# A change to a kernel

A Trainium2 kernel in raw Bass. Each change is traced through the code before it is run; then its result is given, and at the end why.

## The inputs

From the reference program:

~~~python
kernel_name = 'mk_flamingo_gated_d4_seqx_r8_a62a6b'
~~~

The reference program's inputs, by name, type and shape:

~~~text
x: float32 [32, 64, 128]
ctx_1024: float32 [32, 64, 128]
fside_BxS_0: float32 [32, 64]
mask_BxS2_bk0: bool [32, 64]
g_xattn: float32 [4]
g_ffn: float32 [4]
L0_xattn_Wk_w: float32 [128, 128]
L0_xattn_Wk_b: float32 [128]
L0_xattn_Wv_w: float32 [128, 128]
L0_xattn_Wv_b: float32 [128]
L0_ffn_router_w: float32 [8, 128]
L0_ffn_w1: float32 [8, 128, 512]
L0_ffn_w2: float32 [8, 512, 128]
L1_xattn_qn_w: float32 [128]
L1_xattn_qn_b: float32 [128]
L1_xattn_cn_w: float32 [128]
L1_xattn_cn_b: float32 [128]
L1_xattn_Wq: float32 [128, 128]
L1_xattn_bq: float32 [128]
L1_xattn_Wk: float32 [128, 128]
L1_xattn_bk: float32 [128]
L1_xattn_Wv: float32 [128, 128]
L1_xattn_bv: float32 [128]
L1_xattn_Wo: float32 [128, 128]
L1_xattn_bo: float32 [128]
L1_ffn_wg: float32 [128, 8]
L1_ffn_w1: float32 [8, 128, 512]
L1_ffn_w2: float32 [8, 512, 128]
L2_xattn_tab_g: float32 [128]
L2_xattn_tab_b: float32 [128]
L2_xattn_vid_g: float32 [128]
L2_xattn_vid_b: float32 [128]
L2_xattn_Wq: float32 [128, 768]
L2_xattn_Wk: float32 [128, 768]
L2_xattn_Wv: float32 [128, 768]
L2_xattn_q_g: float32 [768]
L2_xattn_q_b: float32 [768]
L2_xattn_k_g: float32 [768]
L2_xattn_k_b: float32 [768]
L2_xattn_Wo: float32 [768, 128]
L2_xattn_bo: float32 [128]
L2_ffn_weight: float32 [128, 128]
L3_xattn_W_gate: float32 [128, 128]
L3_xattn_b_gate: float32 [128]
L3_xattn_W_lin: float32 [256, 128]
L3_xattn_b_lin: float32 [128]
L3_ffn_ln1_scale: float32 [128]
L3_ffn_ln1_shift: float32 [128]
L3_ffn_wq: float32 [128, 128]
L3_ffn_wk: float32 [128, 128]
L3_ffn_wv: float32 [128, 128]
L3_ffn_wo: float32 [128, 128]
L3_ffn_bo: float32 [128]
L3_ffn_ln2_scale: float32 [128]
L3_ffn_ln2_shift: float32 [128]
L3_ffn_gate_w: float32 [128, 8]
L3_ffn_w1: float32 [8, 128, 256]
L3_ffn_w2: float32 [8, 128, 256]
L3_ffn_w3: float32 [8, 256, 128]
~~~

## The kernel

This version passes the check below. Parts that the changes do not touch are left out, as marked.

~~~python
from contextlib import ExitStack
import numpy as np
import concourse.bass as bass
from concourse import mybir
F32 = mybir.dt.float32
BF16 = mybir.dt.bfloat16
I32 = mybir.dt.int32
U32 = mybir.dt.uint32
U8 = mybir.dt.uint8
ALU = mybir.AluOpType
ACT = mybir.ActivationFunctionType
AX = mybir.AxisListType
P = 128
C = 128
B, SEQ = 32, 64
TOK = B * SEQ
NT = TOK // P
# ... lines 18 to 30 left out
LN_EPS = 1e-5
# ... lines 32 to 37 left out
COL = {n: i for i, n in enumerate(COLS)}
ROWV = ["bv0", "bv1", "bo1", "bo2", "b_gate", "b_lin", "bo3"]
ROW = {n: i for i, n in enumerate(ROWV)}
SQ = ["wq0", "wv0", "wq1", "wk1", "wv1", "wo1", "w_gate", "w_lin_r", "w_lin_h", "wq3", "wk3", "wv3", "wo3", "w_bitT"]
SQI = {n: i for i, n in enumerate(SQ)}
FIRST_LOADS, REST_LOADS = 7, 5
N_PHASES = 8
class Ring:
    def __init__(self, n, lag, body=2):
        self.n, self.lag, self.body = n, lag, body
    def run(self, eng, stages):
        body = self.body
        first = -(-(self.lag + 2) // body) * body
        last = self.n - self.n % body
        def step(i, par):
            for stage, lag in stages:
                t = i - lag
                if isinstance(i, int) and not 0 <= t < self.n:
                    continue
                stage(t, (par - lag) % body)
        for i in range(min(first, self.n + self.lag)):
            step(i, i % body)
        if last > first:
            with eng.Fori(first // body, last // body) as several:
                for par in range(body):
                    step(several * body + par, par)
        for i in range(max(first, last), self.n + self.lag):
            step(i, i % body)
def upto(v, most):
    return min(v, most) if isinstance(v, int) else v
def build(nc, io):
    with ExitStack() as ctx:
        def sb(name, shape, dt=F32):
            return ctx.enter_context(nc.sbuf_tensor(name, shape, dt))
# ... lines 72 to 74 left out
        def sem(name):
            if name not in sems:
                sems[name] = ctx.enter_context(nc.semaphore(name))
            return sems[name]
        x = sb("x", [P, NT, C])
        y3 = sb("y3", [P, NT, C])
        hn = sb("hn", [P, NT, C])
        ctxn = sb("ctxn", [P, NT, C])
# ... lines 83 to 94 left out
        w2 = [sb(f"w2_{n}", [P, NE * HJ * C]) for n in range(2)]
# ... lines 96 to 109 left out
        before = sb("before", [P, P])
        powm = sb("powm", [P, NT])
# ... lines 112 to 116 left out
        spare = sb("spare", [P, TOP2_BLOCKS])
        runmask = sb("runmask", [P, NE, NT])
        tokid = sb("tokid", [P, NT])
        st = sb("st", [P, NT, 6])
        st_a = sb("st_a", [P, NT])
        st_b = sb("st_b", [P, NT])
        st_c = sb("st_c", [P, NT])
        mean = sb("mean", [P, NT])
# ... lines 125 to 131 stand in the diff
        hT = two("hT", [P, P])
        cT = two("cT", [P, P])
        QT = two("QT", [P, P])
        Kb = two("Kb", [P, HPG, P])
        Vb = two("Vb", [P, GROUPS * PAIR, 4, 2, HD])
        headsum = sb("headsum", [P, 2, 2, 2, HD])
        Pr = two("Pr", [P, HEADS * SEQ])
        PT = two("PT", [P, HEADS * SEQ])
# ... lines 140 to 143 left out
        kn = [y3[:, :, :].rearrange("p t c -> p (t c)")[:, u * INNER:(u + 1) * INNER] for u in range(2)]
# ... lines 145 to 189 left out
        xb = [QT2[u % 2][:, (0, 3 * C)[u // 2]:(C, 4 * C)[u // 2]] for u in range(4)]
        xbT = [QT2[u][:, C:2 * C] for u in range(2)]
# ... lines 192 to 194 left out
        yb = [QT2[u % 2][:, (2 * C, 4 * C)[u // 2]:(3 * C, 5 * C)[u // 2]] for u in range(4)]
        hc = OT
        rows_h = nc.dram_tensor("rows_h", (TOK, C), F32).ap()
        rows_tok = nc.dram_tensor("rows_tok", (2 * TOK + ROWS, C), F32).ap()
        bank = ctx.enter_context(nc.psum_tensor("bank", [P, 8, 512], F32))
        flat = bank[:, :, :].rearrange("p b n -> p (b n)")
        block = ctx.enter_context(nc.Block())
# ... lines 202 to 205 left out
        def row(name):
            return rows[0:1, ROW[name], :]
        def tile(buf, t):
            return buf[:, bass.ds(t, 1), :].rearrange("p a c -> p (a c)")
        def at(buf, t):
            return buf[:, bass.ds(t, 1)]
        def toks(buf, t):
            return buf[:, bass.ds(t * P, P)]
# ... lines 214 to 227 stand in the diff
        MOE = ["f0", "f1", "m3"]
        ROUTE = {"f0": 0, "f1": NT, "m3": 2 * NT}
        NBLK = {"f0": TOP2_BLOCKS, "f1": TOP1_BLOCKS, "m3": TOP2_BLOCKS}
        BB = {"f0": 0, "f1": TOP2_BLOCKS, "m3": TOP2_BLOCKS + TOP1_BLOCKS}
        KTOP = {"f0": 2, "f1": 1, "m3": 2}
        SC = {"f0": 0, "f1": 2, "m3": 3}
        HT_READER = {"x2": ("q2_done", 0), }
        HT_READER.update({n: ("v_done", c) for n, c in ATT.items()})
        HT_READER.update({n: ("lg_done", c) for n, c in ROUTE.items()})
        PH = ["x0", "f0", "x1", "f1", "x2", "f2", "x3", "a3", "m3"]
        PHI = {n: i for i, n in enumerate(PH)}
        def phases():
            return PH[:N_PHASES + 1] if N_PHASES >= 8 else PH[:N_PHASES]
        def phase_start(eng, name):
            if PHI[name]:
                eng.wait_ge(sem("phase_done"), PHI[name])
            if name == "f0":
                eng.wait_ge(sem("pool_ready"), 2)
                eng.wait_ge(sem("rest_in"), 16 * REST_LOADS)
        def second_rows(name):
            return ctxn if name == "m3" else y3
# ... lines 249 to 253 left out
        xl3 = Ring(NT, 5, 4)
        bit = Ring(NT, 3)
# ... lines 256 to 274 left out
        def _(sp):
            xv = io["x"].rearrange("(t p) c -> p t c", p=P)
            for q in range(4):
                ts = slice(q * NT // 4, (q + 1) * NT // 4)
                sp.dma_start(x[:, ts, :], xv[:, ts, :]).then_inc(sem(f"x_in{q}"), 16)
# ... lines 280 to 287 left out
            sp.dma_start(ctxn[:, :, :], io["ctx"].rearrange("(t p) c -> p t c", p=P)).then_inc(sem("ctx_in"), 16)
# ... lines 289 to 296 left out
            def expert_weights(k):
# ... lines 298 to 304 left out
                for e in range(NE):
                    sp.dma_start(w2[k][:, e * n * C:(e + 1) * n * C].rearrange("p (j c) -> p j c", c=C),
# ... lines 307 to 309 left out
            for name in phases():
# ... lines 311 to 317 left out
                tiles = 4
                for q in range(NT // tiles):
                    for j in range(KTOP[name]):
                        r = slice(j * TOK + q * tiles * P, j * TOK + (q + 1) * tiles * P)
                        into = hn if j == 0 else second_rows(name)
                        sp.dma_start(into[:, q * tiles:(q + 1) * tiles, :],
                                     rows_tok[r, :].rearrange("(t p) c -> p t c", p=P)).then_inc(sem(f"gathered{q}"), 16)
                if name == "f0":
                    sp.wait_ge(sem("phase_done"), PHI[name] + 1)
                    expert_weights(2)
            sp.wait_ge(sem("phase_done"), len(phases()))
# ... lines 329 to 331 left out
        def _(pool):
            g = nc.gpsimd
            chain = [0]
            def link(ins):
                chain[0] += 1
                ins.then_inc(sem("pool_chain"), 1)
                pool.wait_ge(sem("pool_chain"), chain[0])
# ... lines 339 to 344 left out
            link(g.memset(powm[:, :], -0.5))
# ... lines 346 to 359 left out
            def later_constants():
# ... lines 361 to 372 left out
                count_up(rowid1[:, :], slot[:, 0:1], [[0, 1]], 1, 1)
                count_up(tileid[:, 0, :], slot[:, :], [[1, NT]], 0, 0)
                count_up(tileid[:, 1, :], slot[:, :], [[1, NT]], NT, 0)
                count_up(iotab[:, :], slot_src[:, :].bitcast(I32), [[1, TOP2_BLOCKS]], 0, 0)
                count_up(spare[:, :], slot_src[:, :].bitcast(I32), [[P, TOP2_BLOCKS]], 2 * TOK, 1)
                count_up(iotap[:, :], KT2[0][:, 0:P].bitcast(I32), [[1, P]], 0, 0)
                link(g.memset(runmask[:, :, :], 1.0))
                link(g.memset(runmask[:, :, 0:1], 0.0))
# ... lines 381 to 396 stand in the diff
                        after(pool, sem("v_done"), ATT[name] + t - 1)
                        g.tensor_copy(cT[u][:, :], toks(ctxT, t)).then_inc(sem("cT_ready"), 1)
                    att.run(pool, [(stage, 0)])
                    later_constants()
                if name == "x2":
                    def pow_rows(mv, rr, var, ready):
                        def stage(t, u):
                            pool.wait_ge(sem(var), t + 1)
                            g.tensor_tensor(rr[u][:, :], mv[u][:, 1:2], powm[:, 0:1], ALU.pow).then_inc(sem(ready + "_c"), 1)
# ... lines 406 to 420 left out
                    att2.run(pool, [(pow_rows(qmv, qr, "qvar", "qr_ready"), 1), (pow_rows(kmv, kr, "kvar", "kr_ready"), 1),
                                    (stage_keys, 0), (stage_values, 2), (pnorm, 3)])
                if name == "x3":
                    def keep_ctx(t, u):
                        after(pool, sem("r3_done"), t - 1)
                        g.tensor_copy(cT[u % 2][:, :], tile(ctxn, t)).then_inc(sem("cs3_ready"), 1)
                    def keep_h(t, u):
                        pool.wait_ge(sem("hs_ready"), TB[name] + t + 1)
                        g.tensor_copy(tile(y3, t), hs[u % 2][:, :]).then_inc(sem("hs_kept"), 1)
                    xl3.run(pool, [(keep_h, 0), (keep_ctx, 2)])
                if name in MOE:
# ... lines 432 to 434 left out
                    pre.run(pool, [(keep_h, 0)])
                    pool.wait_ge(sem("slots_ready"), MOE.index(name) + 1)
                    pool.wait_ge(sem("rows_stored"), 16 * (MOE.index(name) + 1))
                    nb, base = NBLK[name], BB[name]
                    ahead = 6
                    for i in range(nb + ahead):
                        if i < nb:
                            after(pool, sem("xbT1"), base + i - 3)
                            g.indirect_dma_start(xb[i % 4], None, rows_h[:, :],
                                                 bass.IndirectOffsetOnAxis(ap=slot_src[:, i:i + 1], axis=0)) \
                                .then_inc(sem(f"xb_in{i % 4}"), 16)
                        if i >= ahead:
                            b = i - ahead
# ... lines 448 to 453 stand in the diff
            act.wait_ge(sem("first_in"), 16 * FIRST_LOADS)
            a.activation(gates[:, :], gates_raw[:, :], ACT.Tanh).then_inc(sem("gates_ready"), 1)
            def evac_hT(name, region, w=None, b=None):
                def stage(t, u):
                    act.wait_ge(sem("t1_done"), TB[name] + t + 1)
                    after(act, sem(HT_READER[name][0]), HT_READER[name][1] + t - 1)
                    if w:
                        ins = a.activation(hT[u][:, :], region, ACT.Identity, bias=col(b), scale=col(w))
# ... lines 462 to 471 left out
            for name in phases():
                phase_start(act, name)
                if name in ATT:
                    base = ATT[name]
                    affine = {"x0": (None, None), "x1": ("qn_w1", "qn_b1"), "a3": ("ln1_w", "ln1_b")}[name]
                    bias_q = {"x0": "bq0", "x1": "bq1", "a3": None}[name]
# ... lines 478 to 493 left out
                    own_ctx = [(stage_ctx("cn_w1", "cn_b1", "v_done", base), 0)] if name == "x1" else []
                    att.run(act, [(evac_PT, 3), (evac_Q, 1), (expo, 2), (evac_hT(name, TO_ps, *affine), 0)] + own_ctx)
                if name == "x2":
# ... lines 497 to 502 left out
                    def scaled_rows(dst, done, gain, shift, ready):
                        def stage(t, u):
                            act.wait_ge(sem(done), t + 1)
# ... lines 506 to 511 left out
                    def norm_rows(dst, src, rr, mv, ready, done, used):
                        def stage(t, u):
                            act.wait_ge(sem(ready), t + 1)
                            after(act, sem(used), t - 1)
                            a.activation(dst[u].rearrange("p (k n) -> p k n", k=2), src, ACT.Identity,
                                         bias=mv[u][:, 0:1], scale=rr[u][:, 0:1]).then_inc(sem(done), 1)
# ... lines 518 to 531 left out
                    att2.run(act, [(scaled_rows(KT2, "ktr2", "kg", "kb", "KT2_first"), 2),
# ... lines 533 to 536 left out
                if name == "f2":
# ... lines 538 to 541 left out
                    bit.run(act, [(evac_bT, 1)])
                if name == "x3":
                    def expo(t, u):
                        act.wait_ge(sem("m3_ready"), 2 * (t + 1))
                        after(act, sem("pt3_done"), t - 1)
                        for b in range(PAIR):
                            half = slice(b * SEQ, (b + 1) * SEQ)
# ... lines 549 to 562 left out
                    def tanh_l(t, u):
                        act.wait_ge(sem("l3_done"), t + 1)
                        after(act, sem("x3_upd"), t - 1)
# ... lines 566 to 570 left out
                    xl3.run(act, [(evac_PT3, 2), (expo, 1), (evac_rT, 3), (sig, 1), (evac_h, 0), (tanh_l, 4)])
                if name in MOE:
                    affine = ("ln2_w", "ln2_b") if name == "m3" else (None, None)
                    n = MOE.index(name)
# ... lines 575 to 577 left out
                    pre.run(act, [(evac_hT(name, TO_ps, *affine), 0)] + [(evac_z, 3)] * (name == "f0"))
                    act.wait_ge(sem("gate_in"), n + 1)
                    if name == "f1":
# ... lines 581 to 589 left out
                    def evac_xbT(b, u):
                        act.wait_ge(sem("xbT1"), base + b + 1)
                        after(act, sem("h_done"), base + b - 1)
                        if name == "m3":
# ... lines 594 to 597 left out
                    def hidden(b, u):
                        act.wait_ge(sem("h_done"), base + b + 1)
                        if name == "m3":
                            after(act, sem("g3_prod"), b - 1)
                            a.activation(G[u % 2][:, 0:HID3], bank[:, u % 2, 0:HID3], ACT.Silu).then_inc(sem("g_act"), 1)
                        else:
                            after(act, sem("gtr_done"), base + b - 1)
                            fn = ACT.Gelu if name == "f0" else ACT.Relu
                            a.activation(G[u % 2][:, :], bank[:, u % 2, :], fn).then_inc(sem("g_act"), 1)
                    def evac_y(b, u):
                        act.wait_ge(sem("yps_done"), base + b + 1)
                        after(act, sem(f"yb_out{u}"), 4 * (base + b - u))
                        a.activation(yb[u], bank[:, 4 + u % 2, 0:C], ACT.Copy).then_inc(sem("yb_ready"), 1)
                    late = blocks_lag(name)
                    Ring(nb, late, 4).run(act, [(evac_xbT, 0), (hidden, 1), (evac_y, late)])
        @block.tensor
        def _(pe):
# ... lines 615 to 617 left out
            def t1(name, region):
                def stage(t, u):
# ... lines 620 to 623 left out
                    if name == "x2":
# ... lines 625 to 627 left out
            for name in phases():
                phase_start(pe, name)
                if name in ATT:
                    base = ATT[name]
                    wq, wk, wv = {"x0": ("wq0", "wv0", "wv0"), "x1": ("wq1", "wk1", "wv1"), "a3": ("wq3", "wk3", "wv3")}[name]
                    def qkv(t, u):
                        src = hT if name == "a3" else cT
                        pe.wait_ge(sem("hT_ready"), TB[name] + t + 1)
                        mm(Q_ps, sq(wq), hT[u][:, :], start=True, stop=True)
                        if name != "a3":
                            pe.wait_ge(sem("cT_ready"), base + t + 1)
                        mm(K_ps, sq(wk), src[u][:, :], start=True, stop=True)
                        for b in range(PAIR):
                            for half in range(2):
                                v_out = V_ps[half * SEQ:(half + 1) * SEQ, :].rearrange("p (m b f) -> p b m f", b=PAIR, m=GROUPS)
                                ins = mm(v_out[:, b, :, :],
                                         src[u][:, b * SEQ:(b + 1) * SEQ], sq(wv), start=True, stop=True)
                        ins.then_inc(sem("v_done"), 1)
                    def scores(g):
                        def stage(t, u):
# ... lines 648 to 651 left out
                            if name == "x1":
# ... lines 653 to 655 left out
                            if name == "a3":
# ... lines 657 to 659 left out
                            rows32 = slice(32 * g, 32 * g + 32)
                            for b in range(PAIR):
                                half = slice(b * SEQ, (b + 1) * SEQ)
                                ins = mm(S_att[half, g, :], QT[u][rows32, half], Kb[u][rows32, :, half],
                                         start=name == "x0", stop=True, skip_group_check=name != "x0")
# ... lines 665 to 678 left out
                    def values(t, u):
# ... lines 680 to 682 left out
                        for r in range(2):
                            for m in range(GROUPS):
                                f32 = slice(32 * m, 32 * m + 32)
# ... lines 686 to 688 left out
                        for b in range(PAIR):
                            for r in range(2):
                                for m in range(GROUPS):
                                    f32 = slice(32 * m, 32 * m + 32)
# ... lines 693 to 697 left out
                    def project(t, u):
                        pe.wait_ge(sem("O_ready"), base + t + 1)
                        if name == "x0":
                            nc.tensor.transpose(OY_ps, OT[u][:, :], ident[:, :]).then_inc(sem("y_done"), 1)
                            return
                        i = {"x1": 1, "a3": 3}[name]
                        mm(OY_ps, OT[u][:, :], sq(f"wo{i}"), start=True, stop=False)
                        mm(OY_ps, ones[0:1, :], row(f"bo{i}"), start=False, stop=True).then_inc(sem("y_done"), 1)
                    att.run(pe, [(qkv, 1), (values, 3), (scores(0), 1), (scores(1), 1), (transpose_P(0), 2),
                                 (t1(name, TO_ps), 0), (scores(2), 1), (transpose_P(1), 2), (transpose_P(2), 2),
                                 (scores(3), 1), (project, 3), (transpose_P(3), 2)])
                if name == "x2":
# ... lines 710 to 734 left out
                    def transpose_rows(src, ready, freed, done):
                        def stage(t, u):
                            pe.wait_ge(sem(ready), t + 1)
                            freed(t)
                            for i in range(CH2):
                                ins = nc.tensor.transpose(C2[:, i // 3, (i % 3) * P:(i % 3 + 1) * P],
                                                          src[u][:, i * P:(i + 1) * P], ident[:, :])
                            ins.then_inc(sem(done), 1)
                        return stage
                    def await_scores2(t, u):
# ... lines 745 to 747 left out
                        after(pe, sem("x2_upd"), t - 1)
                    def scores2(t, u):
                        for i in range(CH2):
                            for p in range(2):
                                for b in range(PAIR):
                                    half = slice(b * SEQ, (b + 1) * SEQ)
                                    hrow = slice(p * DH2, (p + 1) * DH2)
                                    tok = slice(i * P + b * SEQ, i * P + (b + 1) * SEQ)
# ... lines 756 to 758 left out
                    def values2(t, u):
# ... lines 760 to 763 left out
                        for i in range(CH2):
                            for p in range(2):
                                m, hf = i // 2, i % 2
                                for b in range(PAIR):
                                    krow = slice(hf * SEQ, (hf + 1) * SEQ)
# ... lines 769 to 774 left out
                    def project2(t, u):
                        pe.wait_ge(sem("OT2_ready"), t + 1)
                        pe.wait_ge(sem("sub2"), upto(t + 2, NT))
                        after(pe, sem("x2_upd"), t)
# ... lines 779 to 784 left out
                    att2.run(pe, [
# ... lines 786 to 791 left out
                if name == "f2":
# ... lines 793 to 800 left out
                    def yb_(t, u):
                        pe.wait_ge(sem("bT_ready"), t + 1)
                        after(pe, sem("xb_upd"), t)
                        mm(bank[:, 1, 0:C], bitT[u][:, :], wbit[:, :], start=True, stop=True).then_inc(sem("yb_done"), 1)
                    bit.run(pe, [(tb, 1), (yb_, 2)])
                if name == "x3":
# ... lines 807 to 828 left out
                    xl3.run(pe, [(pt3, 2), (gate_scores, 1), (r3, 3), (t1(name, TO_ps), 0), (l3, 4)])
                if name in MOE:
                    k = MOE.index(name)
# ... lines 832 to 839 left out
                    pre.run(pe, [(t1(name, TO_ps), 0)] + [(t1_ctx, 3)] * (name == "f0") + [(logits, 1)])
# ... lines 841 to 857 left out
                    def expert(b, u):
                        if name == "f1":
                            return (b - u % 2) * (nj * C // 2)
                        e = nc.tensor.value_load(blke[0:1, bass.ds(b, 1)], min_val=0, max_val=NE - 1)
                        return e * (nj * C)
# ... lines 863 to 866 left out
                    def hid(b, u):
                        off = expert(b, u) * (HID // (nj * C))
                        pe.wait_ge(sem("xbT_ready"), base + b + 1)
                        after(pe, sem("g_act"), base + b - 1)
                        if name == "m3":
# ... lines 872 to 874 left out
                    def tg(b, u):
                        src_g = G3 if name == "m3" else G
                        pe.wait_ge(sem("g3_prod" if name == "m3" else "g_act"), (0 if name == "m3" else base) + b + 1)
# ... lines 878 to 882 left out
                    def down(b, u):
# ... lines 884 to 886 left out
                        for j in range(nj):
                            ins = mm(bank[:, 4 + u % 2, 0:C], GT[u % 2][:, j * P:(j + 1) * P], w2[k][:, bass.ds(off + j * C, C)],
                                     start=j == 0, stop=j == nj - 1)
                        ins.then_inc(sem("yps_done"), 1)
                    late = blocks_lag(name)
                    Ring(nb, late, 4).run(pe, [(tblk, 0), (tg, late - 1), (hid, 1), (down, late)])
        @block.vector
        def _(dve):
            v = nc.vector
            chain = [0]
            def link(ins):
                chain[0] += 1
                ins.then_inc(sem("dve_chain"), 1)
# ... lines 900 to 948 stand in the diff
                    v.tensor_scalar(hs[u % 2][:, :], tile(xs, t), at(mean, t), at(rs, t), ALU.subtract, ALU.mult) \
                        .then_inc(sem("hs_ready"), 1)
                return stage
            def gx(layer):
                return gates[:, layer:layer + 1]
            def gf(layer):
                return gates[:, 4 + layer:5 + layer]
            def mask_rows():
                link(v.tensor_copy(maskf[:, :, :].rearrange("b t s -> b (t s)"),
                                   maskraw[:, :, :].rearrange("b t s -> b (t s)").bitcast(U8)))
                link(v.tensor_reduce(maskall[:, :], maskf[:, :, :], AX.X, ALU.min))
                link(v.tensor_tensor(maskf[:, :, 0], maskf[:, :, 0], maskall[:, :], ALU.subtract))
                link(v.tensor_scalar(maskrow[:, :, :], maskf[:, :, :], NEG, None, ALU.mult))
# ... lines 962 to 968 stand in the diff
                    dve.wait_ge(sem("gates_ready"), 1)
                if name in ATT:
                    base = ATT[name]
                    bias_k = {"x0": "bk0", "x1": "bk1", "a3": None}[name]
                    bias_v = {"x0": 0, "x1": 1, "a3": None}[name]
                    def keys(t, u):
                        dve.wait_ge(sem("QT_ready"), base + t + 1)
                        after(dve, sem("s_done"), base + t - 1)
# ... lines 977 to 980 left out
                    def vals(t, u):
                        dve.wait_ge(sem("QT_ready"), base + t + 1)
                        after(dve, sem("pv_done"), base + t - 1)
                        for half in range(2):
                            r = slice(half * SEQ, (half + 1) * SEQ)
# ... lines 986 to 999 left out
                    def subtract(t, u):
# ... lines 1001 to 1004 left out
                        v.tensor_tensor(Pr[u][:, :].rearrange("p (g h k) -> p g h k", g=GROUPS, h=HPG), s4(u), mb,
                                        ALU.subtract).then_inc(sem("sub_done"), 1)
# ... lines 1007 to 1012 left out
                    def update(t, u):
                        dve.wait_ge(sem("y_done"), base + t + 1)
                        dve.wait_ge(sem("pv_done"), base + upto(t + 2, NT))
                        if name == "a3":
                            ins = v.tensor_tensor(tile(y3, t), OY_ps, tile(y3, t), ALU.add)
                        else:
                            ins = v.scalar_tensor_tensor(tile(x, t), OY_ps, gx({"x0": 0, "x1": 1}[name]), tile(x, t),
                                                         ALU.mult, ALU.add)
                        ins.then_inc(sem("x_upd"), 1)
                    def keep_rows(t, u):
                        v.tensor_scalar(tile(y3, t), tile(x, t), at(mean, t), at(rs1, t), ALU.subtract, ALU.mult) \
                            .then_inc(sem("y3_kept"), 1)
# ... lines 1025 to 1034 stand in the diff
                    def bn_rows(ps, stt, mv, done, ready, var_sem):
                        def stage(t, u):
                            dve.wait_ge(sem(done), t + 1)
                            after(dve, sem(ready), t - 1)
                            for k in range(2):
                                v.bn_stats(stt[u][:, k, :], ps[:, k, :]).then_inc(sem(var_sem + "_c"), 1)
                            dve.wait_ge(sem(var_sem + "_c"), 4 * t + 2)
                            v.memset(aggr_gap[:, :], 0.0)
# ... lines 1043 to 1047 left out
                            v.tensor_scalar(mv[u][:, 1:2], mv[u][:, 1:2], LN_EPS, None, ALU.add).then_inc(sem(var_sem), 1)
                            dve.wait_ge(sem(var_sem + "_c"), 4 * t + 4)
                        return stage
                    def scaled_rows(dst, done, gain, shift, ready):
                        def stage(t, u):
                            dve.wait_ge(sem(done), t + 1)
# ... lines 1054 to 1061 left out
                    def row_max2(t, u):
# ... lines 1063 to 1068 left out
                        v.tensor_tensor(Pr[u][:, 0:INNER].rearrange("p (a i k) -> p a i k", a=2, i=CH2), s4b(), mb,
                                        ALU.subtract).then_inc(sem("sub2"), 1)
                    def sums2(t, u):
                        dve.wait_ge(sem("exp2"), t + 1)
                        v.tensor_reduce(mx[u][:, 0:H2], Pr[u][:, 0:INNER].rearrange("p (h k) -> p h k", h=H2), AX.X,
                                        ALU.add).then_inc(sem("sum2"), 1)
                        dve.wait_ge(sem("sum2"), t + 1)
                        after(dve, sem("pn2"), t - 1)
                        v.reciprocal(rinv[u][:, 0:H2], mx[u][:, 0:H2]).then_inc(sem("rinv2"), 1)
                    def update2(t, u):
                        dve.wait_ge(sem("y2_done"), t + 1)
                        v.scalar_tensor_tensor(tile(x, t), Y2_ps, gx(2), tile(x, t), ALU.mult, ALU.add) \
                            .then_inc(sem("x2_upd"), 1)
# ... lines 1082 to 1088 stand in the diff
                if name == "f2":
                    link(v.tensor_reduce(wstat[:, 0:1], sq("w_bitT"), AX.X, ALU.add, apply_absolute_value=True))
                    v.engine_nop().then_inc(sem("wabs"), 1)
                    dve.wait_ge(sem("wsum"), 1)
                    link(v.tensor_scalar(wstat[:, 1:2], bank[:, 7, 0:1], 1.0 / (C * C), BIT_EPS, ALU.mult, ALU.add))
                    link(v.reciprocal(wstat[:, 2:3], wstat[:, 1:2]))
                    link(v.tensor_scalar(wbtmp[:, :], sq("w_bitT"), wstat[:, 2:3], ROUND, ALU.mult, ALU.add))
                    link(v.tensor_scalar(wbtmp[:, :], wbtmp[:, :], ROUND, -1.0, ALU.subtract, ALU.max))
# ... lines 1097 to 1102 stand in the diff
                        c = sem("bit_chain")
                        dve.wait_ge(sem("bit_rows"), t + 1)
                        v.tensor_reduce(bits[u][:, 0:1], hs[u][:, :], AX.X, ALU.max, apply_absolute_value=True).then_inc(c, 1)
                        dve.wait_ge(c, 6 * t + 1)
                        v.tensor_scalar(bits[u][:, 1:2], bits[u][:, 0:1], BIT_EPS, None, ALU.add).then_inc(c, 1)
                        dve.wait_ge(c, 6 * t + 2)
                        v.reciprocal(bits[u][:, 2:3], bits[u][:, 1:2]).then_inc(c, 1)
                        v.tensor_tensor(bits[u][:, 3:4], bits[u][:, 1:2], wstat[:, 3:4], ALU.mult).then_inc(c, 1)
                        dve.wait_ge(c, 6 * t + 4)
                        v.tensor_scalar(hs[u][:, :], hs[u][:, :], bits[u][:, 2:3], 127.0, ALU.mult, ALU.mult).then_inc(c, 1)
                        dve.wait_ge(c, 6 * t + 5)
                        v.tensor_scalar(hs[u][:, :], hs[u][:, :], 127.0, ROUND, ALU.min, ALU.add).then_inc(c, 1)
                        dve.wait_ge(c, 6 * t + 6)
                        after(dve, sem("bt_done"), t - 1)
                        v.tensor_scalar(bitq[u][:, :], hs[u][:, :], ROUND, -128.0, ALU.subtract, ALU.max) \
                            .then_inc(sem("bitq_ready"), 1)
                        dve.wait_ge(sem("bitq_ready"), t + 1)
                    def updateb(t, u):
# ... lines 1121 to 1127 stand in the diff
                    def max3(t, u):
                        dve.wait_ge(sem("s3_done"), t + 1)
                        after(dve, sem("exp3"), 2 * (t - 1))
                        for b in range(PAIR):
                            half = slice(b * SEQ, (b + 1) * SEQ)
                            v.tensor_reduce(sm3[u % 2][half, 0:1], bank[half, 1, half], AX.X, ALU.max, negate=True) \
                                .then_inc(sem("m3_ready"), 1)
                    def norm3(t, u):
# ... lines 1136 to 1139 left out
                    def update3x(t, u):
                        c = sem("x3_chain")
                        dve.wait_ge(sem("hn3"), t + 1)
                        dve.wait_ge(sem("hs_kept"), t + 1)
                        v.scalar_tensor_tensor(hn3[u % 2], hn3[u % 2], at(pw, t), tile(y3, t), ALU.mult, ALU.subtract) \
                            .then_inc(c, 1)
                        dve.wait_ge(sem("th3"), t + 1)
                        v.tensor_scalar(tile(hn, t), tile(hn, t), 0.5, 0.5, ALU.mult, ALU.add).then_inc(c, 1)
                        dve.wait_ge(c, 4 * t + 2)
                        v.tensor_tensor(tmp3[u % 2], tile(hn, t), hn3[u % 2], ALU.mult).then_inc(c, 1)
                        dve.wait_ge(c, 4 * t + 3)
                        v.tensor_tensor(tmp3[u % 2], tmp3[u % 2], tile(y3, t), ALU.add).then_inc(c, 1)
# ... lines 1152 to 1158 stand in the diff
                    k = MOE.index(name)
                    def take_logits(t, u):
# ... lines 1161 to 1167 stand in the diff
                    pre.run(dve, [(norm(name, xs, ("hn_kept", ROUTE[name])), 0)] + [(norm_ctx, 3)] * (name == "f0")
                            + [(take_logits, 2)])
                    dve.wait_ge(sem("lg_ready"), ROUTE[name] + NT)
                    def over_e(m):
                        return m.unsqueeze(2).to_broadcast([P, NT, NE])
                    def over_t(m):
                        return m.unsqueeze(1).to_broadcast([P, NT, NE])
                    def first_max(scores, best, onehot):
# ... lines 1176 to 1182 left out
                    if KTOP[name] == 2:
# ... lines 1184 to 1187 left out
                        v.tensor_tensor(wt[1][:, :], rm[1][:, :], rm[0][:, :], ALU.subtract).then_inc(sem("gate_in"), 1)
                    else:
                        link(v.tensor_copy(ohs[:, :, :], oh[0][:, :, :]))
                        v.engine_nop().then_inc(sem("oh_ready"), 1)
                        v.tensor_tensor(rt[:, :, :], lg[:, :, :], over_e(rm[0][:, :]), ALU.subtract) \
                            .then_inc(sem("gate_in"), 1)
                    gate = gf({"f0": 0, "f1": 1, "m3": 3}[name])
# ... lines 1195 to 1210 left out
                    link(v.tensor_tensor(rn[:, :, :], rscan[:, :, :], rn[:, :, :], ALU.subtract))
                    link(v.tensor_tensor(rt[:, :, :], cnt, rn[:, :, :].rearrange("p e t -> p t e"), ALU.add))
                    if KTOP[name] == 2:
# ... lines 1214 to 1217 left out
                        link(v.tensor_tensor(blk[:, 2, :], blk[:, 1, :], blk[:, 0, :], ALU.subtract))
# ... lines 1219 to 1225 left out
                    for j in range(KTOP[name]):
                        link(v.tensor_tensor(lg2[:, :, :], rt[:, :, :], oh[j][:, :, :], ALU.mult))
                        link(v.tensor_reduce(slotf[:, :], lg2[:, :, :], AX.X, ALU.add))
                        if KTOP[name] == 1:
# ... lines 1230 to 1235 left out
                            link(v.tensor_tensor(slotf[:, :], slotf[:, :], rk[:, :], ALU.subtract))
# ... lines 1237 to 1259 left out
                    link(v.tensor_scalar(g0, g0, 1.0, 0.0, ALU.subtract, ALU.max))
                    link(v.tensor_scalar(g2, g0, float(TOK), -float(TOK), ALU.is_ge, ALU.mult))
                    link(v.tensor_tensor(slot_src[:, 0:nb], g0, g2, ALU.add))
                    link(v.tensor_tensor(g0, g0, spare[:, 0:nb], ALU.subtract))
# ... lines 1264 to 1271 left out
                            .then_inc(sem("g3_prod"), 1)
                    def evac_GT(b, u):
                        dve.wait_ge(sem("gtr_done"), base + b + 1)
                        after(dve, sem("yps_done"), base + b - 1)
                        w = HID if k < 2 else HID3
                        v.tensor_copy(GT[u][:, 0:w], bank[:, 2 + u, 0:w]).then_inc(sem("GT_ready"), 1)
                    late = blocks_lag(name)
                    Ring(nb, late).run(dve, [(evac_GT, late - 1)] + [(product3, 1)] * (name == "m3"))
# ... lines 1280 to 1285 stand in the diff
                        dve.wait_ge(sem(f"gathered{q}"), 16 * (SC[name] + KTOP[name]))
                        ts = slice(q * tiles, (q + 1) * tiles)
                        for j in range(KTOP[name]):
                            rowsj = hn if j == 0 else second
                            link(v.tensor_tensor(rowsj[:, ts, :], rowsj[:, ts, :],
                                                 wt[j][:, ts].unsqueeze(2).to_broadcast([P, tiles, C]), ALU.mult))
                            link(v.tensor_tensor(x[:, ts, :], x[:, ts, :], rowsj[:, ts, :], ALU.add))
# ... lines 1293 to 1298 stand in the diff
    from concourse.bass_utils import run_bass_kernel_spmd
    a = {k: np.asarray(v) for k, v in inputs.items()}
    xi, ci = a["x"].reshape(TOK, C), a["ctx_1024"].reshape(TOK, C)
    vec = {"bq0": "L0_xattn_Wk_b", "bk0": "L0_xattn_Wv_b", "qn_w1": "L1_xattn_qn_w", "qn_b1": "L1_xattn_qn_b",
           "cn_w1": "L1_xattn_cn_w", "cn_b1": "L1_xattn_cn_b", "bq1": "L1_xattn_bq", "bk1": "L1_xattn_bk",
           "tab_g": "L2_xattn_tab_g", "tab_b": "L2_xattn_tab_b", "vid_g": "L2_xattn_vid_g", "vid_b": "L2_xattn_vid_b",
           "ln1_w": "L3_ffn_ln1_scale", "ln1_b": "L3_ffn_ln1_shift", "ln2_w": "L3_ffn_ln2_scale",
           "ln2_b": "L3_ffn_ln2_shift"}
# ... lines 1307 to 1311 left out
    square = [a["L0_xattn_Wk_w"].T, a["L0_xattn_Wv_w"].T] + [a[f"L1_xattn_{n}"].T for n in ("Wq", "Wk", "Wv", "Wo")] + [
        a["L3_xattn_W_gate"], a["L3_xattn_W_lin"][:C], a["L3_xattn_W_lin"][C:]] + [
            a[f"L3_ffn_{n}"] for n in ("wq", "wk", "wv", "wo")] + [a["L2_ffn_weight"].T]
    arrays = {
        "x": xi, "ctx": ci, "ctxT": ci.T, "cols": np.stack(columns, 1), "rows": np.stack(rowv), "wsq": np.stack(square),
# ... lines 1317 to 1329 left out
    io["out"] = nc.dram_tensor("out_dram", (TOK, C), F32, kind="ExternalOutput").ap()
    build(nc, io)
    r = run_bass_kernel_spmd(nc, [feed], core_ids=[0])
    return r.results[0]["out_dram"].reshape(B, SEQ, C)
~~~

## The check

Each version is built for the chip and then run in the instruction-level simulator with its race detector on. The run must end, and the outputs must be finite and agree with the reference within bounds. A version can fail by a data race, a semaphore race, a deadlock, NaN or inf, wrong values, a read of memory that it has not written, or a refusal by the build. The simulator fills memory that was never written with NaN and refuses most reads of bytes that still belong to an earlier tile.

## Change 1, to the kernel above

~~~diff
--- before.py
+++ after.py
@@ -125,7 +125,9 @@
         var = sb("var", [P, NT])
         veps = sb("veps", [P, NT])
         rs = sb("rs", [P, NT])
+        veps1 = sb("veps1", [P, NT])
         rs1 = sb("rs1", [P, NT])
+        st_ctx = sb("st_ctx", [P, NT, 6])
         meanc = sb("meanc", [P, NT])
         rsc = sb("rsc", [P, NT])
         hs = two("hs", [P, C])
@@ -214,14 +216,19 @@
         def after(eng, s, n):
             if not isinstance(n, int) or n > 0:
                 eng.wait_ge(s, n)
-        LNS = [("x0", False), ("f0", False), ("ctx", False), ("x1", True), ("f1", False), ("x2", True), ("f2", False),
-               ("x3", False), ("a3", True), ("m3", False)]
-        POW = {}
+        TWICE = ("x1", "x2", "a3")
+        EARLY = 3 * NT // 4
+        STATS = ["x0", "f0", "x1", "f1", "x2", "f2", "x3", "a3", "m3"]
+        TILES_OF = {"all": slice(0, NT), "early": slice(0, EARLY), "late": slice(EARLY, NT)}
+        VARS, POWS = {}, {}
         n = 0
-        for name, twice in LNS:
-            POW[name] = n
-            n += 2 if twice else 1
-        LNI = {name: i for i, (name, _) in enumerate(LNS)}
+        for name in STATS:
+            for part in ["all"] if name == "x0" else ["early", "late"]:
+                n += 2 if name == "a3" else 1
+                VARS[name, part], POWS[name, part] = len(VARS) + 1, n
+            if name == "f0":
+                n += 1
+                VARS["ctx", "all"], POWS["ctx", "all"] = len(VARS) + 1, n
         LOOPS = ["x0", "f0", "x1", "f1", "x2", "x3", "a3", "m3"]
         TB = {name: NT * i for i, name in enumerate(LOOPS)}
         ATT = {"x0": 0, "x1": NT, "a3": 2 * NT}
@@ -381,16 +388,18 @@
                 for u in range(2):
                     link(g.memset(P3[u][:, :], 0.0))
                 g.engine_nop().then_inc(sem("pool_ready"), 1)
-            def powers(name, count):
-                for k in range(count):
-                    pool.wait_ge(sem("var_ready"), POW[name] + k + 1)
-                    g.tensor_tensor((rsc if name == "ctx" else rs)[:, :], veps[:, :], powm[:, :], ALU.pow) \
-                        .then_inc(sem("rstd_ready"), 1)
+            def powers(name, part):
+                ts = TILES_OF[part]
+                pool.wait_ge(sem("var_ready"), VARS[name, part])
+                g.tensor_tensor((rsc if name == "ctx" else rs)[:, ts], veps[:, ts], powm[:, ts], ALU.pow) \
+                    .then_inc(sem("rstd_ready"), 1)
+                if name == "a3":
+                    g.tensor_tensor(rs1[:, ts], veps1[:, ts], powm[:, ts], ALU.pow).then_inc(sem("rstd_ready"), 1)
             for name in phases():
                 phase_start(pool, name)
-                powers(name, 2 if dict(LNS)[name] else 1)
+                powers(name, "all" if name == "x0" else "late")
                 if name == "f0":
-                    powers("ctx", 1)
+                    powers("ctx", "all")
                 if name == "x0":
                     pool.wait_ge(sem("ctxT_in"), 16)
                     def stage(t, u):
@@ -448,6 +457,8 @@
                             pool.wait_ge(sem("yb_ready"), base + b + 1)
                             g.indirect_dma_start(rows_tok[:, :], bass.IndirectOffsetOnAxis(ap=slot_dst[:, b:b + 1], axis=0),
                                                  yb[b % 4], None).then_inc(sem(f"yb_out{b % 4}"), 16)
+                if name != phases()[-1]:
+                    powers(PH[PHI[name] + 1], "early")
         @block.scalar
         def _(act):
             a = nc.scalar
@@ -900,49 +911,48 @@
                 dve.wait_ge(sem("dve_chain"), chain[0])
             def tile_stats(src, t):
                 v.bn_stats(tile(st, t), tile(src, t)).then_inc(sem("bn_done"), 1)
-            def next_stats(src, updated, base=0):
+            def next_stats(name, src, updated, base=0):
+                done = []
                 def stage(t, u):
                     dve.wait_ge(sem(updated), base + t + 1)
                     tile_stats(src, t)
+                    if isinstance(t, int) and t >= EARLY and not done and name != phases()[-1]:
+                        done.append(t)
+                        row_scales(PH[PHI[name] + 1], "early")
                 return stage
-            def stats(name, src, meanwhile=None):
-                i, twice = LNI[name], dict(LNS)[name]
-                mn = meanc if name == "ctx" else mean
-                if name == "x0":
-                    for q in range(4):
-                        dve.wait_ge(sem(f"x_in{q}"), 16)
-                        for t in range(q * NT // 4, (q + 1) * NT // 4):
-                            tile_stats(src, t)
+            parts = [0]
+            def row_scales(name, part):
+                ts = TILES_OF[part]
+                mn, sums = (meanc, st_ctx) if name == "ctx" else (mean, st)
                 if name == "ctx":
-                    dve.wait_ge(sem("ctx_in"), 16)
-                    with dve.Fori(0, NT // 4) as t4:
-                        for k in range(4):
-                            tile_stats(src, t4 * 4 + k)
-                dve.wait_ge(sem("bn_done"), (i + 1) * NT)
-                v.tensor_tensor(st_a[:, :], st[:, :, 1], st[:, :, 4], ALU.add).then_inc(sem("st_parts"), 1)
-                v.tensor_tensor(st_b[:, :], st[:, :, 1], st[:, :, 4], ALU.subtract).then_inc(sem("st_parts"), 1)
-                v.tensor_tensor(st_c[:, :], st[:, :, 2], st[:, :, 5], ALU.add).then_inc(sem("st_parts"), 1)
-                dve.wait_ge(sem("st_parts"), 3 * (i + 1))
-                link(v.tensor_scalar(mn[:, :], st_a[:, :], 0.5, None, ALU.mult))
-                link(v.scalar_tensor_tensor(st_b[:, :], st_b[:, :], 0.25, st_b[:, :], ALU.mult, ALU.mult))
-                link(v.scalar_tensor_tensor(var[:, :], st_c[:, :], 1.0 / C, st_b[:, :], ALU.mult, ALU.add))
-                if name == "ctx":
-                    dve.wait_ge(sem("rstd_ready"), POW["f0"] + 1)
-                v.tensor_scalar(veps[:, :], var[:, :], LN_EPS, None, ALU.add).then_inc(sem("var_ready"), 1)
-                if name == "ctx":
-                    return
-                if meanwhile:
-                    meanwhile()
-                dve.wait_ge(sem("rstd_ready"), POW[name] + 1)
-                if twice:
-                    link(v.tensor_copy(rs1[:, :], rs[:, :]))
-                    link(v.tensor_tensor(st_a[:, :], var[:, :], rs1[:, :], ALU.mult))
-                    link(v.tensor_tensor(st_b[:, :], st_a[:, :], rs1[:, :], ALU.mult))
-                    v.tensor_scalar(veps[:, :], st_b[:, :], LN_EPS, None, ALU.add).then_inc(sem("var_ready"), 1)
-                    dve.wait_ge(sem("rstd_ready"), POW[name] + 2)
-                    link(v.tensor_tensor(rs[:, :], rs[:, :], rs1[:, :], ALU.mult))
+                    dve.wait_ge(sem("ctx_summed"), NT)
+                    dve.wait_ge(sem("rstd_ready"), POWS["f0", "late"])
+                else:
+                    dve.wait_ge(sem("bn_done"), NT * STATS.index(name) + ts.stop)
+                parts[0] += 3
+                v.tensor_tensor(st_a[:, ts], sums[:, ts, 1], sums[:, ts, 4], ALU.add).then_inc(sem("st_parts"), 1)
+                v.tensor_tensor(st_b[:, ts], sums[:, ts, 1], sums[:, ts, 4], ALU.subtract).then_inc(sem("st_parts"), 1)
+                v.tensor_tensor(st_c[:, ts], sums[:, ts, 2], sums[:, ts, 5], ALU.add).then_inc(sem("st_parts"), 1)
+                dve.wait_ge(sem("st_parts"), parts[0])
+                link(v.tensor_scalar(mn[:, ts], st_a[:, ts], 0.5, None, ALU.mult))
+                link(v.scalar_tensor_tensor(st_b[:, ts], st_b[:, ts], 0.25, st_b[:, ts], ALU.mult, ALU.mult))
+                link(v.scalar_tensor_tensor(var[:, ts], st_c[:, ts], 1.0 / C, st_b[:, ts], ALU.mult, ALU.add))
+                if name in TWICE:
+                    link(v.tensor_scalar(veps1[:, ts], var[:, ts], LN_EPS, None, ALU.add))
+                    v.scalar_tensor_tensor(veps[:, ts], veps1[:, ts], LN_EPS, var[:, ts], ALU.mult, ALU.add) \
+                        .then_inc(sem("var_ready"), 1)
+                else:
+                    v.tensor_scalar(veps[:, ts], var[:, ts], LN_EPS, None, ALU.add).then_inc(sem("var_ready"), 1)
+            def await_scales(name, t):
+                if name != "x0" and isinstance(t, int) and t == 2:
+                    row_scales(name, "late")
+                    if name == "f0":
+                        row_scales("ctx", "all")
+                part = "all" if name == "x0" else "early" if isinstance(t, int) and t < EARLY else "late"
+                dve.wait_ge(sem("rstd_ready"), POWS[name, part])
             def norm(name, xs, also=None):
                 def stage(t, u):
+                    await_scales(name, t)
                     after(dve, sem("t1_done"), TB[name] + t - 1)
                     if also:
                         after(dve, sem(also[0]), also[1] + t - 1)
@@ -962,7 +972,12 @@
             for name in phases():
                 phase_start(dve, name)
                 xs = y3 if name == "m3" else x
-                stats(name, xs, {"f0": lambda: stats("ctx", ctxn), "x1": mask_rows}.get(name))
+                if name == "x0":
+                    for q in range(4):
+                        dve.wait_ge(sem(f"x_in{q}"), 16)
+                        for t in range(q * NT // 4, (q + 1) * NT // 4):
+                            tile_stats(x, t)
+                    row_scales(name, "all")
                 if name == "x0":
                     dve.wait_ge(sem("pool_ready"), 1)
                     dve.wait_ge(sem("first_in"), 16 * FIRST_LOADS)
@@ -1025,10 +1040,14 @@
                     def update3(t, u):
                         dve.wait_ge(sem("y3_kept"), t + 1)
                         update(t, u)
+                    def ctx_stats(t, u):
+                        dve.wait_ge(sem("ctx_in"), 16)
+                        v.bn_stats(tile(st_ctx, t), tile(ctxn, t)).then_inc(sem("ctx_summed"), 1)
                     a3 = name == "a3"
                     att.run(dve, [(row_max, 2), (norm(name, xs), 0), (subtract, 2), (keys, 1), (vals, 1)]
                             + [(keep_rows, 0)] * a3 + [(update3 if a3 else update, 4), (normalise, 3),
-                                                       (next_stats(y3 if a3 else x, "x_upd", base), 4)])
+                                                       (next_stats(name, y3 if a3 else x, "x_upd", base), 4)]
+                            + [(ctx_stats, 4)] * (name == "x0"))
                     dve.wait_ge(sem("x_upd"), base + NT)
                     v.engine_nop().then_inc(sem("phase_done"), 1)
                 if name == "x2":
@@ -1082,7 +1101,7 @@
                     att2.run(dve, [(update2, 5), (bn_rows(A2, qst, qmv, "q2_done", "qn_ready", "qvar"), 1),
                                    (bn_rows(B2, kst, kmv, "k2_done", "kn_ready", "kvar"), 1),
                                    (scaled_rows(KT2, "ktr2", "kg", "kb", "KT2_second"), 2), (row_max2, 3),
-                                   (norm(name, xs), 0), (next_stats(x, "x2_upd"), 5), (sums2, 3),
+                                   (norm(name, xs), 0), (next_stats(name, x, "x2_upd"), 5), (sums2, 3),
                                    (scaled_rows(QT2, "qtr2", "qg", "qb", "QT2_second"), 1)])
                     dve.wait_ge(sem("x2_upd"), NT)
                     v.engine_nop().then_inc(sem("phase_done"), 1)
@@ -1097,6 +1116,7 @@
                     v.tensor_scalar(wbit[:, :], wbtmp[:, :], 1.0, None, ALU.min).then_inc(sem("wbit_ready"), 1)
                     link(v.scalar_tensor_tensor(wstat[:, 3:4], wstat[:, 1:2], 1.0 / 127.0, gf(2), ALU.mult, ALU.mult))
                     def normb(t, u):
+                        await_scales(name, t)
                         v.tensor_scalar(hs[u][:, :], tile(x, t), at(mean, t), at(rs, t), ALU.subtract, ALU.mult) \
                             .then_inc(sem("bit_rows"), 1)
                     def quant(t, u):
@@ -1121,7 +1141,7 @@
                         dve.wait_ge(sem("yb_done"), t + 1)
                         v.scalar_tensor_tensor(tile(x, t), bank[:, 1, 0:C], bits[u][:, 3:4], tile(x, t), ALU.mult,
                                                ALU.add).then_inc(sem("xb_upd"), 1)
-                    bit.run(dve, [(normb, 0), (updateb, 3), (quant, 1), (next_stats(x, "xb_upd"), 3)])
+                    bit.run(dve, [(normb, 0), (updateb, 3), (quant, 1), (next_stats(name, x, "xb_upd"), 3)])
                     dve.wait_ge(sem("xb_upd"), NT)
                     v.engine_nop().then_inc(sem("phase_done"), 1)
                 if name == "x3":
@@ -1152,7 +1172,7 @@
                         dve.wait_ge(c, 4 * t + 4)
                         v.scalar_tensor_tensor(tile(x, t), tmp3[u % 2], gx(3), tile(x, t), ALU.mult, ALU.add) \
                             .then_inc(sem("x3_upd"), 1)
-                    xl3.run(dve, [(norm(name, xs, ("hs_kept", 0)), 0), (max3, 1), (update3x, 5), (norm3, 1), (next_stats(x, "x3_upd"), 5)])
+                    xl3.run(dve, [(norm(name, xs, ("hs_kept", 0)), 0), (max3, 1), (update3x, 5), (norm3, 1), (next_stats(name, x, "x3_upd"), 5)])
                     dve.wait_ge(sem("x3_upd"), NT)
                     v.engine_nop().then_inc(sem("phase_done"), 1)
                 if name in MOE:
@@ -1161,7 +1181,7 @@
                         dve.wait_ge(sem("lg_done"), ROUTE[name] + t + 1)
                         v.tensor_copy(tile(lg, t), L_ps).then_inc(sem("lg_ready"), 1)
                     def norm_ctx(t, u):
-                        dve.wait_ge(sem("rstd_ready"), POW["ctx"] + 1)
+                        dve.wait_ge(sem("rstd_ready"), POWS["ctx", "all"])
                         after(dve, sem("tc_done"), t - 1)
                         v.tensor_scalar(hc[u][:, :], tile(ctxn, t), at(meanc, t), at(rsc, t), ALU.subtract, ALU.mult) \
                             .then_inc(sem("hc_ready"), 1)
@@ -1280,6 +1300,8 @@
                     if name == "m3":
                         dve.wait_ge(sem("t1_done"), TB[name] + NT)
                         link(v.scalar_tensor_tensor(x[:, :, :], y3[:, :, :], gate, x[:, :, :], ALU.mult, ALU.add))
+                    if name == "f0":
+                        mask_rows()
                     second = second_rows(name)
                     tiles = 4
                     for q in range(NT // tiles):
@@ -1293,6 +1315,8 @@
                         if name != "m3":
                             for t in range(q * tiles, (q + 1) * tiles):
                                 tile_stats(x, t)
+                            if (q + 1) * tiles == EARLY and name != phases()[-1]:
+                                row_scales(PH[PHI[name] + 1], "early")
                     v.engine_nop().then_inc(sem("phase_done"), 1)
 def kernel(**inputs):
     import concourse.bacc as bacc
~~~

### Trace

Step 1. The hunks in order.
- Buffers: `veps1` [P, NT] and `st_ctx` [P, NT, 6] are added.
- Tables: `POW` gives way to `VARS` (counts of `var_ready`) and `POWS` (counts of `rstd_ready`), by parts "early" (tiles 0 to 11) and "late" (12 to 15).
- Pool: `powers` handles one part and writes a slice of `rs`, `rsc` or `rs1`. It runs "late" (in x0 "all") after `phase_start` and the next phase's "early" at the end of a phase.
- Vector: `stats` becomes `row_scales`. `next_stats` fires the early part, `await_scales` fires the late part at t == 2, and `norm` and `normb` call it.
- x0 prologue: sums and scales are inline.
- x0 ring: `ctx_stats` fills `st_ctx`, counted by `ctx_summed`.
- x2, f2 and x3: `next_stats` takes the name. `norm_ctx` waits on `POWS["ctx", "all"]`.
- MoE tail: `mask_rows` moves into f0, and early scales follow the third quarter.

Step 2. Do the counts match? With NT = 16 and EARLY = 12, `VARS` gives x0 1, f0 2 and 3, ctx 4, x1 5 and 6, f1 7 and 8, x2 9 and 10. `POWS` is the same up to here. Pool issues x0 all, f0 early (end of x0), f0 late, ctx, x1 early, x1 late, in that order. For a3, n grows by 2 per part and Pool increments twice per part. The tables agree with the issue order on both engines.

Step 3. When does the early part fire? `xl3` is Ring(16, 5, 4): first = 8, dynamic trips to 15, then integers. At lag 5, i = 16 gives t = 11 and i = 17 gives t = 12, which fires. `bit` is Ring(16, 3): at i = 16, t = 13 fires, and 14 tiles have been counted where 12 are needed. In dynamic trips t is not an int, so nothing fires. All lag-0 norms (i up to 15) stand before it on Vector, and before it writes `mean`, `row_scales` waits for `st_parts`, raised by Vector instructions issued after those norms, so the mean overwrite follows its readers. Pool overwrites `rs` only after `var_ready`, which comes from a Vector instruction issued after those norms and a chain of `link` waits.

Step 4. Is `veps` overwritten before Pool reads it? Late and early slices are disjoint. ctx writes all of `veps`, but first `dve.wait_ge(sem("rstd_ready"), POWS["f0", "late"])`, which is 3. x1 early comes after `norm_ctx` waited for 4. That closes.

Step 5. Are the new operands written before they are read? `st_ctx` is filled by 16 `ctx_stats`, and `row_scales("ctx")` waits for `ctx_summed` 16; the ctx load is waited for by `ctx_in`. `veps1` is written by `link(...)` before `var_ready`. Space grows by 64 + 384 = 448 bytes per partition; the total cannot be formed from the printed lines. `mask_rows` in f0 comes after x0's end; `phase_start` for f0 waits for `rest_in`. Which load fills `maskraw` is left out.

Step 6. The algebra of the double norm: `veps` = eps(var + eps) + var. The old product was (var + eps)^-1/2 times (var/(var + eps) + eps)^-1/2, whose inverse square is var + eps(var + eps). Equal. For a3, `rs1` is (var + eps)^-1/2 as before.

Step 7. Pool now stops at the head of each phase after x0 in `powers(name, "late")` until Vector reaches `norm` (in f2 `normb`) t = 2. Does Vector need Pool before that point? For f0, `norm` calls `await_scales` first; `hn_kept` for t = 2 is awaited after it, and for t = 1 the target is 0. For f1, t = 1 asks for 16, already reached in f0. `take_logits` at lag 2 stands after `norm`. No cycle there.

Step 8. x1: Vector at i = 2 runs `row_max` (t = 0) before `norm`. The context rows of x1 are staged by Scalar (`own_ctx`), and Pool's printed work for attention phases is only under `if name == "x0"`. The wait does not come back to Pool in the printed lines.

Step 9. x2 has Pool work: `att2.run(pool, [(pow_rows(qmv, qr, ...), 1), (pow_rows(kmv, kr, ...), 1), (stage_keys, 0), ...])`. All of it stands after `powers("x2", "late")`, whose wait is `var_ready` >= 10. On entry `var_ready` is 9 (x2 early from the f1 tail). The tenth increment comes only from `row_scales("x2", "late")`, called by `await_scales` at t == 2.

Step 10. Vector in x2, by the list order: `update2` 5, `bn_rows` q 1, `bn_rows` k 1, `scaled_rows(KT2, "ktr2", ...)` 2, `row_max2` 3, `norm` 0.
- i = 0: `norm` t = 0 waits for `POWS["x2", "early"]`, which Pool issued at the end of f1. It goes.
- i = 1: `bn_rows` t = 0 for q and k, then `norm` t = 1. The k one waits for `k2_done` >= 1; whether Pool's `stage_keys` feeds it is in left-out lines.
- i = 2: `bn_rows` t = 1, then `scaled_rows` KT2 with t = 0, and only then `norm` t = 2.

Step 11. Can `scaled_rows` t = 0 pass? It does `dve.wait_ge(sem(done), t + 1)`, that is `ktr2` >= 1. `transpose_rows` on the tensor engine increments its `done` after waiting for the rows in `src`. Those rows come from Scalar's `norm_rows`, which waits for `sem(ready)` and uses `scale=rr[u][:, 0:1]`. That scale is written by Pool's `pow_rows`: `g.tensor_tensor(rr[u][:, :], mv[u][:, 1:2], powm[:, 0:1], ALU.pow)`. The exact semaphore arguments of the Scalar and tensor calls are left out, but the data dependence is printed: key transposes need normalised key rows, which need Pool's power of `kvar`.

Step 12. The circle: Vector at i = 2 waits for `ktr2`; the tensor engine waits for Scalar's rows; Scalar waits for Pool's `kr`; Pool waits for `var_ready` 10; Vector issues that only in `norm` t = 2, behind its own wait. The Trainium skill's architecture page says each engine has its own instruction stream and synchronises through semaphores, and its PSUM page calls the Vector queue strict FIFO, so `norm` cannot pass the wait. Before the change, Pool's wait was met before Vector entered the ring, so no circle existed. A second link points the same way: A2 is one buffer, read by `bn_rows` t = 1 while its normalisation for t = 0 also needs Pool.

Step 13. Remaining places: in x3, `norm` stands first in the list, and its late scales precede the `hs_kept` wait at t = 2. a3's `keys` and `vals` draw on Scalar and tensor results. f2's `normb` is first in its list. None is reached before x2.

Step 14. Weighing: the phases x0 to f1 show no fault in the printed lines. In x2 the circular wait does not depend on timing; it holds on every schedule. The forecast is a run that stops in x2 near the third step of its ring, with Pool waiting on `var_ready` and Vector on a result Pool must first make possible.

Verdict before the run: it deadlocks (chance of passing: 4 in 100).

### Result

The version deadlocked.

~~~text
DeadlockException: Deadlock detected!
simulate(): machine quiescent with 42 timeline(s) still parked — deadlock:
  core 0 I-128: parked on SemWait { wait: SyncWait { sync_type: semaphore, id: 110, ant_name: Some("hn_kept"), wait_mode: sem_ge_imm, wait_value: Some(48), wait_reg: None }, receive_overhead_ns: 0 }
  core 0 I-2190: parked on SemWait { wait: SyncWait { sync_type: semaphore, id: 140, ant_name: Some("qr_ready"), wait_mode: sem_ge_imm, wait_value: Some(1), wait_reg: None }, receive_overhead_ns: 8 }
  core 0 I-5603: parked on SemWait { wait: SyncWait { sync_type: semaphore, id: 127, ant_name: Some("cT_ready"), wait_mode: sem_ge_imm, wait_value: Some(33), wait_reg: None }, receive_overhead_ns: 29 }
[cut]
~~~

## Trying a fix

Step 12's circle. The printed part shows `qr_ready` >= 1 unmet, which `pow_rows` behind Pool's `var_ready` 10 supplies; `cT_ready` 33 likely waits behind it, stopping Vector already at `k2_done`. The list is cut. Late scales must therefore precede x2's first `bn_rows`; t == 1 is too late.

~~~diff
--- before.py
+++ after.py
@@ -945,5 +945,5 @@
                     v.tensor_scalar(veps[:, ts], var[:, ts], LN_EPS, None, ALU.add).then_inc(sem("var_ready"), 1)
             def await_scales(name, t):
-                if name != "x0" and isinstance(t, int) and t == 2:
+                if name != "x0" and isinstance(t, int) and t == (0 if name == "x2" else 2):
                     row_scales(name, "late")
                     if name == "f0":
~~~

In x2 `norm` at t = 0 is the first active Vector stage, so `var_ready` reaches 10 with no wait on Pool's ring work, and `pow_rows` can start. All 16 tile sums come from f1's tail, and counts and space are unchanged. x3 and the MoE phases issue late scales before their first wait on new Pool copies. The remaining risk is a fault in f2 to m3 that the stop in x2 hid. Chance of passing: 84 in 100.

The patched version passed the check.

The pass confirms that late scales at `t == 0` cure the cycle in x2, with the other phases left at `t == 2`; no chip ran it. x2 gives up putting them off by two trips. "`pow_rows` ... supplies" is a guess: its printed increment is `sem(ready + "_c")`. "must therefore precede x2's first `bn_rows`" is too strong: that one waits for `q2_done`, and the stop at `k2_done` rests on left-out lines.

## Why change 1 failed

When an engine waits ahead of all its ring stages, the engine that meets that wait must do so before it waits, itself or through a third engine, for any of those stages. Before the change, Vector passed both `rstd_ready` waits of x2 in `stats`, ahead of `att2.run`, so Pool was free when the ring began. The printed part of the message shows no wait on `var_ready` and none on `k2_done`, `qtr2` or `ktr2`; that part of the circle rests on the code and on the patch that passed. The rule comes from the code's waits, plus the PSUM page's strict FIFO queues. A chip would hang too: the hang page names an unsatisfiable set of semaphore waits.

The trace in hindsight. The forecast was right. Step 9 decided it: Pool's wait stands ahead of all its x2 stages.

Step 12, "Vector at i = 2 waits for `ktr2`", and step 14, "near the third step", are likely one step late. The first key product likely never ran, so Vector likely stands in step 1. Step 10 had left that doubt open. Step 10 also ends its list at `norm` and so misses `scaled_rows(QT2, "qtr2", ...)` at lag 1: after `norm` t = 1, still in step 1, it waits for `qtr2` 1, which by the same data dependence as in step 11 needs Pool's power of `qvar`, so Vector could not have reached step 2 even with `k2_done` met.

Steps 10 to 12 leaned on the left-out bodies of `stage_keys`, the Scalar calls and the key products. The patched version bears out step 13 for x3, a3 and f2, whose late scales stay at `t == 2`. Recounted and sound: `VARS`, the firing tiles 12 and 13, 448 bytes, and the algebra of the double norm.

To carry over. When a computation moves from before a pipelined ring into a later trip, check whether another engine waits for it ahead of all its own ring stages, and whether the engine that does the moved work needs any of those stages, directly or through a third engine, in an earlier trip or earlier in the same trip.
